# Feed-forward stage: the LayerNorm offset, first normalisation and residual add move to GpSimd, and the four compute engines' window order is rearranged

A Trainium2 kernel in raw Bass, reviewed for correctness before it was run.

## The reference

~~~python
import numpy as np
import jax
import jax.numpy as jnp
def _softmax(x, axis=-1):
    return jax.nn.softmax(x, axis=axis)
def _gelu(x):
    return jax.nn.gelu(x, approximate=True)
def _silu(x):
    return jax.nn.silu(x)
def _sigmoid(x):
    return jax.nn.sigmoid(x)
def _layernorm(x, axis=-1, eps=1e-05):
    m = jnp.mean(x, axis=axis, keepdims=True)
    v = jnp.var(x, axis=axis, keepdims=True)
    return (x - m) / jnp.sqrt(v + eps)
def _scatter_add(tgt, idx, src, axis=0):
    return tgt.at[idx].add(src)
def _segment_sum(src, seg, n):
    return jax.ops.segment_sum(src, seg, n)
kernel_name = 'mk_sandwich_d1_jaxref_r4_d85eda'
def setup_inputs(seed: int=0):
    np.random.seed(seed)
    _w = jnp.asarray
    def _L0_attn_setup():
        import jax, jax.numpy as jnp
        import numpy as np
        import math
        B, L, D, N2 = (8, 1024, 256, 32)
        def s4d_kernel(log_dt, log_A_real, A_imag, C_real, C_imag, length):
            dt = jnp.exp(log_dt)[:, None]
            A = -jnp.exp(log_A_real) + 1j * A_imag
            dtA = A * dt
            C = (C_real + 1j * C_imag) * (jnp.exp(dtA) - 1.0) / A
            t = jnp.arange(length, dtype=jnp.float32)
            vand = jnp.exp(dtA[:, :, None] * t)
            K = 2.0 * jnp.einsum('dn,dnl->dl', C, vand).real
            return K
        key = jax.random.key(seed)
        ks = jax.random.split(key, 6)
        x = jax.random.normal(ks[0], (B, L, D), dtype=jnp.float32)
        log_dt = jax.random.uniform(ks[1], (D,), minval=math.log(0.001), maxval=math.log(0.1)).astype(jnp.float32)
        log_A_real = jnp.log(0.5 * jnp.ones((D, N2), jnp.float32))
        A_imag = math.pi * jnp.broadcast_to(jnp.arange(N2, dtype=jnp.float32), (D, N2))
        C_real = jax.random.normal(ks[2], (D, N2), dtype=jnp.float32)
        C_imag = jax.random.normal(ks[3], (D, N2), dtype=jnp.float32)
        W = jax.random.normal(ks[4], (D, D), dtype=jnp.float32) / jnp.sqrt(jnp.float32(D))
        b = jax.random.normal(ks[5], (D,), dtype=jnp.float32) * 0.01
        return dict(x=x, log_dt=log_dt, log_A_real=log_A_real, A_imag=A_imag, C_real=C_real, C_imag=C_imag, W=W, b=b)
    _L0_attn_in = _L0_attn_setup()
    def _L0_ffn_setup():
        import jax, jax.numpy as jnp
        import numpy as np
        NUM_EXPERTS = 8
        D_MODEL = 256
        D_FF = 1024
        BATCH, SEQ = (2, 1024)
        key = jax.random.key(seed)
        k_x, k_w1, k_w2 = jax.random.split(key, 3)
        x = jax.random.normal(k_x, (BATCH, SEQ, D_MODEL), dtype=jnp.float32)
        w1 = jax.random.normal(k_w1, (NUM_EXPERTS, D_MODEL, D_FF), dtype=jnp.float32) * (1.0 / np.sqrt(D_MODEL))
        b1 = jnp.zeros((NUM_EXPERTS, D_FF), dtype=jnp.float32)
        w2 = jax.random.normal(k_w2, (NUM_EXPERTS, D_FF, D_MODEL), dtype=jnp.float32) * (1.0 / np.sqrt(D_FF))
        b2 = jnp.zeros((NUM_EXPERTS, D_MODEL), dtype=jnp.float32)
        return {'x': x, 'w1': w1, 'b1': b1, 'w2': w2, 'b2': b2}
    _L0_ffn_in = _L0_ffn_setup()
    _d = {'L0_attn_x': _L0_attn_in['x'], 'L0_attn_log_dt': _L0_attn_in['log_dt'], 'L0_attn_log_A_real': _L0_attn_in['log_A_real'], 'L0_attn_A_imag': _L0_attn_in['A_imag'], 'L0_attn_C_real': _L0_attn_in['C_real'], 'L0_attn_C_imag': _L0_attn_in['C_imag'], 'L0_attn_W': _L0_attn_in['W'], 'L0_attn_b': _L0_attn_in['b'], 'L0_ffn_w1': _L0_ffn_in['w1'], 'L0_ffn_b1': _L0_ffn_in['b1'], 'L0_ffn_w2': _L0_ffn_in['w2'], 'L0_ffn_b2': _L0_ffn_in['b2']}
    _x0 = _d['L0_attn_x']
    _d['L0_attn_x'] = jax.random.normal(jax.random.fold_in(jax.random.key(seed), 1), (8, 1024, 256), dtype=_x0.dtype)
    del _x0
    return _d
def reference(L0_attn_x, L0_attn_log_dt, L0_attn_log_A_real, L0_attn_A_imag, L0_attn_C_real, L0_attn_C_imag, L0_attn_W, L0_attn_b, L0_ffn_w1, L0_ffn_b1, L0_ffn_w2, L0_ffn_b2):
    def _L0_attn_ref(x, log_dt, log_A_real, A_imag, C_real, C_imag, W, b):
        import jax, jax.numpy as jnp
        import numpy as np
        import math
        B, L, D, N2 = (8, 1024, 256, 32)
        def s4d_kernel(log_dt, log_A_real, A_imag, C_real, C_imag, length):
            dt = jnp.exp(log_dt)[:, None]
            A = -jnp.exp(log_A_real) + 1j * A_imag
            dtA = A * dt
            C = (C_real + 1j * C_imag) * (jnp.exp(dtA) - 1.0) / A
            t = jnp.arange(length, dtype=jnp.float32)
            vand = jnp.exp(dtA[:, :, None] * t)
            K = 2.0 * jnp.einsum('dn,dnl->dl', C, vand).real
            return K
        Bb, Ll, Dd = x.shape
        K = s4d_kernel(log_dt, log_A_real, A_imag, C_real, C_imag, Ll)
        n_fft = 2 * Ll
        x_t = jnp.transpose(x, (0, 2, 1))
        k_f = jnp.fft.rfft(K, n=n_fft)
        x_f = jnp.fft.rfft(x_t, n=n_fft)
        y = jnp.fft.irfft(x_f * k_f[None], n=n_fft)[:, :, :Ll]
        y = jnp.transpose(y, (0, 2, 1))
        y = jax.nn.gelu(y, approximate=False)
        return y @ W.T + b
    def _L0_ffn_ref(x, w1, b1, w2, b2):
        import jax, jax.numpy as jnp
        import numpy as np
        NUM_EXPERTS = 8
        D_MODEL = 256
        D_FF = 1024
        BATCH, SEQ = (2, 1024)
        B, S, D = x.shape
        E = w1.shape[0]
        T = B * S // E
        tokens = x.reshape(E, T, D)
        h = jnp.einsum('etd,edf->etf', tokens, w1) + b1[:, None, :]
        h = jax.nn.gelu(h)
        y = jnp.einsum('etf,efd->etd', h, w2) + b2[:, None, :]
        return y.reshape(B, S, D)
    x = L0_attn_x
    x = x + _layernorm(_L0_attn_ref(_layernorm(x, axis=-1), L0_attn_log_dt, L0_attn_log_A_real, L0_attn_A_imag, L0_attn_C_real, L0_attn_C_imag, L0_attn_W, L0_attn_b), axis=-1)
    x = x + _layernorm(_L0_ffn_ref(_layernorm(x, axis=-1), L0_ffn_w1, L0_ffn_b1, L0_ffn_w2, L0_ffn_b2), axis=-1)
    return x
_drawn_inputs = setup_inputs
def setup_inputs(seed=0):
    import zlib
    import numpy as np
    out = dict(_drawn_inputs(seed))
    spreads = {'L0_attn_log_A_real': (-0.6931471824645996, 0.2),
     'L0_ffn_b1': (0.0, 0.1),
     'L0_ffn_b2': (0.0, 0.1)}
    factors = {'L0_attn_b': 5.985}
    for name, (base, spread) in spreads.items():
        noise = np.random.default_rng([zlib.crc32(name.encode()), seed]).standard_normal(out[name].shape)
        drawn = base * np.exp(spread * noise) if base else spread * noise
        out[name] = jnp.asarray(drawn.astype(out[name].dtype))
    for name, factor in factors.items():
        out[name] = (out[name] * factor).astype(out[name].dtype)
    return out
~~~

## The kernel before

This version passed the check below.

Parts that the change does not touch are left out, as marked.

~~~python
from contextlib import ExitStack
import concourse.bass as bass
from concourse import mybir
F32 = mybir.dt.float32
F16 = mybir.dt.float16
I32 = mybir.dt.int32
ALU = mybir.AluOpType
ACT = mybir.ActivationFunctionType
P = 128
B, L, D = 8, 1024, 256
N = 32
E, F = 8, 1024
C = L // P
CB = C * B
SB = (C - 1) * B
J = P // N
Q = D // J
T = P + 1
GQ = 8
GC = GQ * J
G = Q // GQ
KD = D // P
KF = F // P
ST = 4
EPS = 1e-5
PI = 3.14159265358979
TWO_PI = 6.283185
INV_2PI = 0.15915494309189535
PI_HI, PI_LO = 6.28125, 0.0019353071795864769
LN2_HI, LN2_LO = 0.693359375, -2.12194440054690583e-4
EXP_STEPS = 15
MAGIC = 12582912.0
Y_SCALE, W_SCALE = 64.0, 64.0
C_ID, C_REV, C_POW, C_MASK = 0, P, 2 * P, 2 * P + T
C_END = C_MASK + GQ * GC
def mixer_prologue(nc, io, sh):
    with ExitStack() as ctx:
        def sb(name, shape, dt=F32):
            return ctx.enter_context(nc.sbuf_tensor(name, shape, dt))
        def sem(name):
            return ctx.enter_context(nc.semaphore(name))
# ... lines 42 to 53 left out
        ps = ctx.enter_context(nc.psum_tensor("psP", [P, 6, Q], F32))
# ... lines 55 to 63 left out
        def _(sp):
# ... lines 65 to 69 left out
            for b in range(B):
                sp.wait_ge(x_free, b + 1)
                sp.dma_start(xraw[:, b % 2], io["x"][b].rearrange("(c p) d -> p c d", p=P)).then_inc(x_in[b % 2], 16)
            sp.wait_ge(cst, 1)
            sp.dma_start(io["kpad"].rearrange("(h p) t -> p h t", p=P)[:, :, P:2 * P], zeros[:]).then_inc(pad_done, 16)
# ... lines 75 to 95 left out
        @block.gpsimd
        def _(pool):
            pool.memset(zeros[:], 0.0).then_inc(cst, 1)
            with pool.Fori(0, B // 2) as i:
                for p in range(2):
                    pool.wait_ge(var_ready, 2 * i + p + 2)
                    pool.tensor_tensor(rstd[:, p], small[:, p, 4], minus_half[:], ALU.pow).then_inc(rstd_ready, 1)
            pool.wait_ge(par_ready, 1)
            with pool.Fori(0, G // 2) as i:
                for p in range(2):
                    pool.wait_ge(e_done, 2 * i + p + 1)
                    alpha = sh["modes"][:, 0, bass.ds((2 * i + p) * GQ, GQ)].unsqueeze(2).broadcast_to([P, GQ, T])
                    pool.tensor_tensor(earg[:, p], tcol.unsqueeze(1).broadcast_to([P, GQ, T]), alpha,
                                       ALU.mult).then_inc(earg_ready, 1)
        @block.vector
        def _(dve):
# ... lines 112 to 183 left out
            with dve.Fori(0, B // 2) as i:
                for p in range(2):
                    b = 2 * i + p
                    dve.wait_ge(x_in[p], 16 * i + 16)
                    for c in range(C):
                        last = dve.bn_stats(stats[:, p, c, :], xraw[:, p, c, :])
                    last.then_inc(stat_step, 1)
                    dve.wait_ge(stat_step, 7 * b + 1)
                    s = [stats[:, p, :, k] for k in range(6)]
                    tt(small[:, p, 0], s[1], s[4], ALU.add).then_inc(stat_step, 1)
                    tt(small[:, p, 1], s[1], s[4], ALU.subtract).then_inc(stat_step, 1)
                    tt(small[:, p, 2], s[2], s[5], ALU.add).then_inc(stat_step, 1)
                    dve.wait_ge(stat_step, 7 * b + 4)
                    ts(small[:, p, 5], small[:, p, 0], 0.5, None, ALU.mult).then_inc(stat_step, 1)
                    stt(out=small[:, p, 3], in0=small[:, p, 1], scalar=0.25, in1=small[:, p, 1],
                        op0=ALU.mult, op1=ALU.mult).then_inc(stat_step, 1)
                    ts(small[:, p, 2], small[:, p, 2], 1.0 / D, EPS, ALU.mult, ALU.add).then_inc(stat_step, 1)
                    dve.wait_ge(stat_step, 7 * b + 7)
                    tt(small[:, p, 4], small[:, p, 2], small[:, p, 3], ALU.add).then_inc(var_ready, 1)
                for p in range(2):
                    b = 2 * i + p
# ... lines 205 to 210 left out
def mixer_groups(nc, io, sh):
    with ExitStack() as ctx:
        def sb(name, shape, dt=F32):
            return ctx.enter_context(nc.sbuf_tensor(name, shape, dt))
        def psum(name, shape, dt=F32):
            return ctx.enter_context(nc.psum_tensor(name, shape, dt))
        def sem(name):
            return ctx.enter_context(nc.semaphore(name))
# ... lines 219 to 250 left out
        GL = J
# ... lines 252 to 277 left out
        @block.gpsimd
        def _(pool):
            def feed(g, p):
                if not (isinstance(g, int) and g < 2):
                    pool.wait_ge(k_done, g - 1)
                for k in range(2):
                    pool.tensor_tensor(weights[:, p, k], mask, over(mode(2 + k, g), GC), ALU.mult).then_inc(w_ready, 1)
            pool.memset(half_pi[:], PI / 2).then_inc(cst, 1)
            feed(0, 0)
            feed(1, 1)
# ... lines 288 to 291 left out
        def _(act):
# ... lines 293 to 300 left out
            def evacuate(g):
                if not isinstance(g, int) or g > 0:
                    act.wait_ge(z_ready, 2 * g)
                for k in range(4):
# ... lines 305 to 307 left out
                act.wait_ge(k_done, g + 1)
                if not isinstance(g, int) or g > 0:
                    act.wait_ge(k_stored, 16 * g)
                act.activation(ksb[:], psK[0:GC, 0:P], ACT.Copy).then_inc(k_copied, 1)
            def stage(g, p):
                if not isinstance(g, int) or g > 0:
                    act.wait_ge(y_ready, J * g)
                act.activation(xg[:, p], sh["xn"][:, bass.ds(g * GC, GC), :], ACT.Copy).then_inc(x_staged, 1)
# ... lines 316 to 339 left out
        def _(pe):
            def feed(g, p):
# ... lines 342 to 349 left out
                for q in range(GQ):
                    for k in range(2):
                        last = pe.matmul(psK[0:GC, 0:P], weights[:, p, k, q], table[:, p, k, q, 0:P],
                                         start=(q == 0 and k == 0), stop=(q == GQ - 1 and k == 1))
                last.then_inc(k_done, 1)
                pe.wait_ge(x_staged, g + 1)
                pe.wait_ge(tin_ready, 4 * g + 5)
                for h in range(2):
                    if not isinstance(g, int) or g > 0:
                        pe.wait_ge(z_step, 8 * g - 3 + 3 * h)
                    for q in range(GQ // 2):
# ... lines 361 to 367 left out
            def body(g, p, last_group):
# ... lines 369 to 378 left out
                for q in range(GQ):
                    for k in range(2):
                        for j in range(J):
                            last = pe.matmul(psY[:, j, q, B:CB], table[N * j:N * j + N, p, k, q, 0:P],
                                             z[N * j:N * j + N, q, k], start=False, stop=(k == 1),
                                             skip_group_check=True)
                            if q == GQ - 1 and k == 1:
                                last.then_inc(y_ready, 1)
            pe.sem_inc(toep_used, 1)
# ... lines 388 to 391 left out
        def _(dve):
            tt, ts, stt = dve.tensor_tensor, dve.tensor_scalar, dve.scalar_tensor_tensor
            def phases(g):
                tt(turns[:], tcol.unsqueeze(1).broadcast_to([P, GQ, T]), over(mode(1, g), T),
                   ALU.mult).then_inc(frac_step, 1)
                dve.wait_ge(frac_step, 3 * g + 1)
                ts(rounded[:], turns[:], MAGIC, None, ALU.add).then_inc(frac_step, 1)
                dve.wait_ge(frac_step, 3 * g + 2)
                if not isinstance(g, int) or g > 0:
                    dve.wait_ge(trig_step, 3 * g - 1)
                stt(out=frac[:], in0=rounded[:], scalar=MAGIC, in1=turns[:], op0=ALU.subtract,
                    op1=ALU.subtract).then_inc(frac_step, 1)
            def tables(g, p):
                dve.wait_ge(trig_step, 3 * g + 3)
                if not isinstance(g, int) or g > 0:
                    dve.wait_ge(y_ready, J * g)
                mag = sh["mag"][:, bass.ds(g * GQ, GQ), :]
# ... lines 409 to 411 left out
                last_power = table[:, p, 1, :, P:P + 1]
                ts(carry[:, p, :, 0:1], last_power, 1.0, None, ALU.mult).then_inc(carry_step, 1)
                ts(carry[:, p, :, 1:2], last_power, -1.0, None, ALU.mult).then_inc(carry_step, 1)
            def states(g, p):
                ts(dd[:, :, 0:1], mode(4, g).unsqueeze(2), 1.0, None, ALU.mult).then_inc(z_step, 1)
                ts(dd[:, :, 1:2], mode(4, g).unsqueeze(2), -1.0, None, ALU.mult).then_inc(z_step, 1)
                dve.wait_ge(z_step, 8 * g + 2)
                half = GQ // 2
                for h in range(2):
# ... lines 421 to 430 left out
                    dve.wait_ge(y_ready, J * g + J)
                    tt(z[:, rows], za[:, rows], zb[:, rows], ALU.add).then_inc(z_step, 1)
                dve.wait_ge(z_step, 8 * g + 8)
                dve.wait_ge(carry_step, 2 * g + 2)
# ... lines 435 to 440 left out
                for c in range(1, C - 1):
                    tt(a4[:, :, :, c], zc[:, :, :, c - 1], re, ALU.mult).then_inc(rec_step, 1)
                    tt(b4[:, :, :, c], zc[:, :, ::-1, c - 1], im, ALU.mult).then_inc(rec_step, 1)
                    dve.wait_ge(rec_step, n + 4 * c - 2)
                    tt(a4[:, :, :, c], a4[:, :, :, c], b4[:, :, :, c], ALU.add).then_inc(rec_step, 1)
                    dve.wait_ge(rec_step, n + 4 * c - 1)
                    tt(zc[:, :, :, c], zc[:, :, :, c], a4[:, :, :, c], ALU.add).then_inc(rec_step, 1)
                    dve.wait_ge(rec_step, n + 4 * c)
            def remainders(g):
                for j in range(J):
                    dve.wait_ge(hi_done, J * g + j + 1)
                    part = y16[:, bass.ds(g * GC, GC)].rearrange("p (q j) k c -> p j q k c", j=J)[:, j]
                    stt(out=part[:, :, 1], in0=gl[:, j], scalar=Y_SCALE, in1=part[:, :, 0],
                        op0=ALU.mult, op1=ALU.subtract).then_inc(lo_done, 1)
            def body(g, p, last):
                if not last:
                    phases(g + 1)
                if not isinstance(g, int) or g > 0:
                    remainders(g - 1)
                if not last:
                    tables(g + 1, 1 - p)
                states(g, p)
            dve.sem_inc(lo_done, GL)
            phases(0)
            tables(0, 0)
            groups(dve, body)
            remainders(G - 1)
def feed_forward(nc, io, sh):
    S = B * L // (ST * P)
    PAIRS = ST // 2
    LN_STEPS = 9
    TERMS = ((0, 0), (0, 1), (1, 0))
    with ExitStack() as ctx:
        def sb(name, shape, dt=F32):
            return ctx.enter_context(nc.sbuf_tensor(name, shape, dt))
        def psum(name, shape, dt=F32):
            return ctx.enter_context(nc.psum_tensor(name, shape, dt))
        def sem(name):
            return ctx.enter_context(nc.semaphore(name))
        wp_raw = sb("wp_raw", [P, KD, D])
        wp = sb("wp", [P, 2, KD, D], F16)
        w1_raw = sb("w1_raw", [P, KD, F])
        w2_raw = sb("w2_raw", [P, KF, D])
        w1 = sb("w1", [P, 2, 2, KD, F], F16)
        w2 = sb("w2", [P, 2, 2, KF, D], F16)
        bias = sb("bias", [P, D])
        b1_raw = sb("b1_raw", [E * KF, P])
        b1 = sb("b1", [P, E * KF])
        b1_now = sb("b1_now", [P, 2, KF])
        b2 = sb("b2", [P, E, D])
        id16 = sb("id16", [P, P], F16)
        rev16 = sb("rev16", [P, P], F16)
        xres = sb("xres", [P, 4, ST, D])
        yT = sb("yT", [P, 2, KD, 2, P], F16)
        z = sb("zproj", [P, ST, D])
        hin = sb("hin", [P, ST, D])
        hin16 = sb("hin16", [P, 2, ST, D], F16)
        hT = sb("hT", [P, 2, 2, KD, ST, P], F16)
        a32 = sb("a32", [P, 2, ST * P])
        a16 = sb("a16", [P, 2, KF, ST * P], F16)
        ff = sb("ff", [P, 2, ST, D])
        NA, NX, NB = range(3)
        stats = sb("stats_c", [P, 3, ST, 6])
        small = sb("small_c", [P, 3, 4, ST])
        var = sb("var", [P, 3, ST])
        rstd = sb("rstd_c", [P, 3, ST])
        nmr = sb("nmr", [P, 3, ST])
        minus_half = sb("minus_half_c", [P, ST])
        ps_yT = psum("ps_yT", [P, 2, KD, 2, P])
        ps_z = psum("ps_z", [P, 2, D])
        ps_hT = psum("ps_hT", [P, 2, KD, 2, P], F16)
        ps_a = psum("ps_a", [P, 2, ST * P])
        ps_f = psum("ps_f", [P, PAIRS, 2, D])
        start_in, w1_in, w2_in, x_in, stored = (
            sem("start_in"), sem("w1_in"), sem("w2_in"), [sem(f"x_in_c{k}") for k in range(4)],
            [sem("stored0"), sem("stored1")])
        cst, b1_ready, id_done, turned_w, wp_hi, wp_lo, w1_hi, w1_lo, w2_hi, w2_lo = (
            sem("cst_c"), sem("b1_ready"), sem("id_done"), sem("turned_w"), sem("wp_hi"), sem("wp_lo"), sem("w1_hi"), sem("w1_lo"), sem("w2_hi"),
            sem("w2_lo"))
        yT_ready, yT_done, z_ready, hT_ready, hT_done = (
            sem("yT_ready"), sem("yT_done"), sem("z_ready_c"), sem("hT_ready"), sem("hT_done"))
        a_ready, a_hi, a_lo, f_ready = sem("a_ready"), sem("a_hi"), sem("a_lo"), sem("f_ready")
        ln_step, ln_var, ln_rstd, ln_nmr, ln_done = (
            [sem(f"{n}{k}") for k in range(3)] for n in ("ln_step", "ln_var", "ln_rstd", "ln_nmr", "ln_done"))
        x1_done, hin_hi, hin_lo, out_ready = sem("x1_done"), sem("hin_hi"), sem("hin_lo"), sem("out_ready")
        y16 = sh["xn"][:].bitcast(F16).rearrange("p d (k c) -> p d k c", k=2)
        ident = sh["const"][:, C_ID:C_ID + P]
        def windows(body):
# ... lines 529 to 535 left out
            return run
        def known(s, least):
            return not isinstance(s, int) or s >= least
        def there(s):
            return not isinstance(s, int) or s < S
        def expert(s, k, ahead=0):
            if isinstance(s, int):
                return (s + ahead) // 2
            return (s - k) // 2 + (k + ahead) // 2
        block = ctx.enter_context(nc.Block())
        @block.sync
        def _(sp):
# ... lines 548 to 551 left out
            def load_x(s, k):
                sp.dma_start(xres[:, k], io["x"].rearrange("b (u t p) d -> (b u) p t d", p=P, t=ST)[bass.ds(s, 1)]
                             .rearrange("o p t d -> p (o t) d")).then_inc(x_in[k], 16)
            def store(s, k):
                sp.wait_ge(out_ready, s + 1)
                sp.dma_start(io["out"].rearrange("b (u t p) d -> (b u) p t d", p=P, t=ST)[bass.ds(s, 1)]
                             .rearrange("o p t d -> p (o t) d"), ff[:, k % 2]).then_inc(stored[k % 2], 16)
            sp.dma_start(wp_raw[:], io["W"].rearrange("(k p) d -> p k d", p=P)).then_inc(start_in, 16)
            sp.dma_start(b1_raw[:], io["b1"].rearrange("e (k p) -> (e k) p", p=P)).then_inc(start_in, 16)
# ... lines 561 to 570 left out
            def body(s, k):
                if known(s, 1):
                    store(s - 1, k - 1)
                if there(s + 3):
                    load_x(s + 3, (k + 3) % 4)
                e = expert(s, k)
                if k % 2 == 0 and (not isinstance(s, int) or e + 1 < E):
                    sp.wait_ge(w2_lo, e + 1)
                    load_w2(e + 1)
                if k % 2 == 1 and (not isinstance(s, int) or e + 2 < E):
                    sp.wait_ge(w1_lo, e + 2)
                    load_w1(e + 2)
            windows(body)(sp)
            store(S - 1, (S - 1) % 4)
            for p in range(2):
                sp.wait_ge(stored[p], 16 * (S // 2))
        @block.gpsimd
        def _(pool):
            pool.memset(minus_half[:], -0.5).then_inc(cst, 1)
            pool.wait_ge(cst, 1)
            def power(n, s):
                pool.wait_ge(ln_var[n], s + 1)
                pool.tensor_tensor(rstd[:, n], var[:, n], minus_half[:], ALU.pow).then_inc(ln_rstd[n], 1)
            def finish(s, k):
                pool.wait_ge(ln_done[NB], s + 1)
                pool.tensor_tensor(ff[:, k % 2], ff[:, k % 2], xres[:, k], ALU.add).then_inc(out_ready, 1)
            def body(s, k):
                if there(s + 1):
                    power(NA, s + 1)
                if known(s, 1):
                    power(NB, s - 1)
                if there(s + 1):
                    power(NX, s + 1)
                if known(s, 1):
                    finish(s - 1, (k - 1) % 4)
            power(NA, 0)
            power(NX, 0)
            windows(body)(pool)
            power(NB, S - 1)
            finish(S - 1, (S - 1) % 4)
        @block.scalar
        def _(act):
            def evacuate_yT(s, t):
                act.wait_ge(yT_ready, ST * s + t + 1)
                if known(s, 1) or t >= 2:
                    act.wait_ge(z_ready, PAIRS * s + t // 2)
                act.activation(yT[:, t % 2], ps_yT[:, t % 2], ACT.Copy).then_inc(yT_done, 1)
            def normalise(n, s, out, data, tiles=ST):
                act.wait_ge(ln_nmr[n], s + 1)
                for t in range(ST):
                    last = act.activation(out[:, t], data[:, t], ACT.Identity, scale=rstd[:, n, t:t + 1],
                                          bias=nmr[:, n, t:t + 1])
                last.then_inc(ln_done[n], 1)
            def hidden(s, k, f):
                act.wait_ge(a_ready, KF * s + f + 1)
                if k % 2 == 0 and f == 0:
                    act.wait_ge(b1_ready, expert(s, k) + 1)
                b = b1_now[:, k // 2, f:f + 1]
                act.activation(a16[:, 0, f], ps_a[:, f % 2], ACT.Gelu_apprx_tanh, scale=1.0 / W_SCALE, bias=b)
                if known(s, 1) or f >= 2:
                    act.wait_ge(a_lo, KF * s + f - 1)
                act.activation(a32[:, f % 2], ps_a[:, f % 2], ACT.Gelu_apprx_tanh, scale=1.0 / W_SCALE,
                               bias=b).then_inc(a_hi, 1)
            def split_w1(e, ep):
                act.wait_ge(w1_in, 16 * e + 16)
                act.activation(w1[:, ep, 0], w1_raw[:], ACT.Copy, scale=W_SCALE).then_inc(w1_hi, 1)
            def split_w2(e, ep):
                act.wait_ge(w2_in, 16 * e + 16)
                act.activation(w2[:, ep, 0], w2_raw[:], ACT.Copy, scale=W_SCALE).then_inc(w2_hi, 1)
            def body(s, k):
                for f in range(KF):
                    hidden(s, k, f)
                    if f == 1 and there(s + 1):
                        normalise(NA, s + 1, z, z)
                    if f == 2 and known(s, 1):
                        normalise(NB, s - 1, ff[:, (k - 1) % 2], ff[:, (k - 1) % 2])
                    if f == 5 and there(s + 1):
                        normalise(NX, s + 1, hin, xres[:, (k + 1) % 4])
                e = expert(s, k)
                if k % 2 == 0 and (not isinstance(s, int) or e + 1 < E):
                    split_w1(e + 1, (k // 2 + 1) % 2)
                if k % 2 == 1 and (not isinstance(s, int) or e + 1 < E):
                    split_w2(e + 1, (k // 2 + 1) % 2)
                if there(s + 2):
                    for t in range(ST):
                        evacuate_yT(s + 2, t)
            act.wait_ge(turned_w, 1)
            act.activation(wp[:, 0], ps_a[:, 0].rearrange("p (k e) -> p k e", k=KD), ACT.Copy, scale=W_SCALE)\
                .then_inc(wp_hi, 1)
            for t in range(ST):
                evacuate_yT(0, t)
            normalise(NA, 0, z, z)
            split_w1(0, 0)
            split_w2(0, 0)
            normalise(NX, 0, hin, xres[:, 0])
            for t in range(ST):
                evacuate_yT(1, t)
            windows(body)(act)
            normalise(NB, S - 1, ff[:, (S - 1) % 2], ff[:, (S - 1) % 2])
        @block.tensor
        def _(pe):
            def turn_y(s, k, t):
                if known(s, 1) or t >= 2:
                    pe.wait_ge(yT_done, ST * s + t - 1)
                e = expert(s, k)
                c = (k % 2) * ST + t
                for h in range(KD):
                    for part in range(2):
                        tile = y16[:, h * P:(h + 1) * P, part, bass.ds(c * B + e, 1)].rearrange("p d o -> p (d o)")
                        last = pe.matmul(ps_yT[:, t % 2, h, part], tile, rev16[:], start=True, stop=True)
                last.then_inc(yT_ready, 1)
            def project(s, r):
                if known(s, 1) or r == 1:
                    pe.wait_ge(ln_step[NA], LN_STEPS * s + 1 if r == 1 else LN_STEPS * s - LN_STEPS + 3)
                for t in range(2):
                    pe.wait_ge(yT_done, ST * s + 2 * r + t + 1)
                    n = 0
                    for wk, yk in TERMS:
# ... lines 689 to 692 left out
            def turn_h(s, r):
                pe.wait_ge(hin_lo, s + 1)
                if known(s, 1) or r == 1:
                    pe.wait_ge(hT_done, PAIRS * s + r)
                for t in range(2):
# ... lines 698 to 701 left out
            def layer1(s, k, f):
                ep = k // 2
                if known(s, 1) or f >= 2:
                    pe.wait_ge(a_hi, KF * s + f - 1)
                n = 0
                for wk, xk in TERMS:
# ... lines 708 to 711 left out
                last.then_inc(a_ready, 1)
            def layer2(s, k, t):
                ep = k // 2
                if t % 2 == 0 and (known(s, 1)):
                    pe.wait_ge(ln_step[NB], LN_STEPS * s - LN_STEPS + t + 1)
                for f in range(KF):
                    if t == 0:
                        pe.wait_ge(a_lo, KF * s + f + 1)
                    for n, (wk, ak) in enumerate(TERMS):
                        last = pe.matmul(ps_f[:, t // 2, t % 2], a16[:, ak, f, t * P:(t + 1) * P], w2[:, ep, wk, f],
                                         start=(f == 0 and n == 0), stop=(f == KF - 1 and n == 2))
                if t % 2 == 1:
                    last.then_inc(f_ready, 1)
            def body(s, k):
                pe.wait_ge(hT_done, PAIRS * s + PAIRS)
                if k % 2 == 0:
                    pe.wait_ge(w1_lo, expert(s, k) + 1)
                for f in range(KF):
                    layer1(s, k, f)
                if k % 2 == 0:
                    pe.wait_ge(w2_lo, expert(s, k) + 1)
                nxt, nk, far, fk = s + 1, (k + 1) % 4, s + 2, (k + 2) % 4
                layer2(s, k, 0)
                if there(far):
                    turn_y(far, fk, 0)
                    turn_y(far, fk, 1)
                layer2(s, k, 1)
                if there(nxt):
                    turn_h(nxt, 0)
                if there(far):
                    project(far, 0)
                layer2(s, k, 2)
                if there(far):
                    turn_y(far, fk, 2)
                    turn_y(far, fk, 3)
                if there(nxt):
                    turn_h(nxt, 1)
                layer2(s, k, 3)
                if there(far):
                    project(far, 1)
            pe.wait_ge(start_in, 16 * (3 + E))
            for h in range(KD):
                for k in range(KD):
                    last = pe.transpose(ps_a[:, 0, h * D + k * P:h * D + (k + 1) * P], wp_raw[:, k, h * P:(h + 1) * P], ident)
            last = pe.transpose(ps_a[:, 1, 0:E * KF], b1_raw[:], ident[0:E * KF, 0:E * KF])
            last.then_inc(turned_w, 1)
            pe.wait_ge(id_done, 2)
            turn_y(0, 0, 0)
            turn_y(0, 0, 1)
            pe.wait_ge(wp_lo, 2)
            project(0, 0)
            turn_y(0, 0, 2)
            turn_y(0, 0, 3)
            project(0, 1)
            turn_y(1, 1, 0)
            turn_y(1, 1, 1)
            turn_h(0, 0)
            project(1, 0)
            turn_y(1, 1, 2)
            turn_y(1, 1, 3)
            turn_h(0, 1)
            project(1, 1)
            windows(body)(pe)
        @block.vector
        def _(dve):
            tt, ts, stt = dve.tensor_tensor, dve.tensor_scalar, dve.scalar_tensor_tensor
            def biased(n, s, r, out, data, scale, b):
                stt(out=out[:, 2 * r:2 * r + 2], in0=data, scalar=scale, in1=b.unsqueeze(1).broadcast_to([P, 2, D]),
                    op0=ALU.mult, op1=ALU.add).then_inc(ln_step[n], 1)
                dve.wait_ge(ln_step[n], LN_STEPS * s + 2 * r + 1)
                for t in range(2 * r, 2 * r + 2):
                    last = dve.bn_stats(stats[:, n, t], out[:, t])
                last.then_inc(ln_step[n], 1)
            def variance(n, s):
                st = [stats[:, n, :, k] for k in range(6)]
                sm = [small[:, n, k] for k in range(4)]
                dve.wait_ge(ln_step[n], LN_STEPS * s + 4)
                tt(sm[0], st[1], st[4], ALU.add).then_inc(ln_step[n], 1)
                tt(sm[1], st[1], st[4], ALU.subtract).then_inc(ln_step[n], 1)
                tt(sm[2], st[2], st[5], ALU.add).then_inc(ln_step[n], 1)
                dve.wait_ge(ln_step[n], LN_STEPS * s + 7)
                stt(out=sm[3], in0=sm[1], scalar=0.25, in1=sm[1], op0=ALU.mult, op1=ALU.mult).then_inc(ln_step[n], 1)
                ts(sm[2], sm[2], 1.0 / D, EPS, ALU.mult, ALU.add).then_inc(ln_step[n], 1)
                dve.wait_ge(ln_step[n], LN_STEPS * s + 9)
                tt(var[:, n], sm[2], sm[3], ALU.add).then_inc(ln_var[n], 1)
            def offset(n, s):
                dve.wait_ge(ln_rstd[n], s + 1)
                stt(out=nmr[:, n], in0=small[:, n, 0], scalar=-0.5, in1=rstd[:, n], op0=ALU.mult,
                    op1=ALU.mult).then_inc(ln_nmr[n], 1)
            def z_pair(s, r):
                dve.wait_ge(z_ready, PAIRS * s + r + 1)
                if r == 0 and known(s, 1):
                    dve.wait_ge(x1_done, s)
                biased(NA, s, r, z, ps_z[:], 1.0 / (Y_SCALE * W_SCALE), bias[:])
            def f_pair(s, k, r):
                dve.wait_ge(f_ready, PAIRS * s + r + 1)
                if r == 0 and known(s, 2):
                    dve.wait_ge(stored[k % 2], stored_count(s, k))
                e = expert(s, k)
                biased(NB, s, r, ff[:, k % 2], ps_f[:, r], 1.0 / W_SCALE, b2[:, bass.ds(e, 1)].rearrange("p o d -> p (o d)"))
            def stored_count(s, k):
                return 16 * (s // 2) if isinstance(s, int) else 8 * (s - k % 2)
            def residual(s, k):
                dve.wait_ge(ln_done[NA], s + 1)
                dve.wait_ge(x_in[k], 16 * (s // 4) + 16 if isinstance(s, int) else 4 * (s - k) + 16)
                tt(xres[:, k], xres[:, k], z[:], ALU.add).then_inc(x1_done, 1)
                dve.wait_ge(x1_done, s + 1)
                for t in range(ST):
                    last = dve.bn_stats(stats[:, NX, t], xres[:, k, t])
                last.then_inc(ln_step[NX], 4)
                variance(NX, s)
            def split_h(s):
                dve.wait_ge(ln_done[NX], s + 1)
                if known(s, 1):
                    dve.wait_ge(hT_ready, PAIRS * s)
                ts(hin16[:, 0], hin[:], 1.0, None, ALU.mult).then_inc(hin_hi, 1)
                dve.wait_ge(hin_hi, s + 1)
                tt(hin16[:, 1], hin[:], hin16[:, 0], ALU.subtract).then_inc(hin_lo, 1)
            def evacuate_h(s, k, r):
                dve.wait_ge(hT_ready, PAIRS * s + r + 1)
                for h in range(KD):
                    last = dve.tensor_copy(
                        hT[:, k % 2, :, h, 2 * r:2 * r + 2], ps_hT[:, :, h].rearrange("p t k n -> p k t n"))
                last.then_inc(hT_done, 1)
            def lower(s, f):
                dve.wait_ge(a_hi, KF * s + f + 1)
                tt(a16[:, 1, f], a32[:, f % 2], a16[:, 0, f], ALU.subtract).then_inc(a_lo, 1)
            def split_w(e, ep, w, raw, hi, lo):
                dve.wait_ge(hi, e + 1)
                stt(out=w[:, ep, 1], in0=raw[:], scalar=W_SCALE, in1=w[:, ep, 0], op0=ALU.mult,
                    op1=ALU.subtract).then_inc(lo, 1)
            def next_b1(e, ep):
                ts(b1_now[:, ep], b1[:, bass.ds(e * KF, KF)], 1.0, None, ALU.mult).then_inc(b1_ready, 1)
            def body(s, k):
                nxt, nk, far, fk = s + 1, (k + 1) % 4, s + 2, (k + 2) % 4
                lower(s, 0)
                if there(nxt):
                    z_pair(nxt, 1)
                    variance(NA, nxt)
                if known(s, 1):
                    f_pair(s - 1, (k - 1) % 4, 1)
                    variance(NB, s - 1)
                lower(s, 1)
                if there(nxt):
                    offset(NA, nxt)
                if known(s, 1):
                    offset(NB, s - 1)
                lower(s, 2)
                lower(s, 3)
                if there(nxt):
                    residual(nxt, nk)
                lower(s, 4)
                if there(nxt):
                    offset(NX, nxt)
                lower(s, 5)
                lower(s, 6)
                if there(nxt):
                    split_h(nxt)
                lower(s, 7)
                e = expert(s, k)
                if k % 2 == 0 and (not isinstance(s, int) or e + 1 < E):
                    split_w(e + 1, (k // 2 + 1) % 2, w1, w1_raw, w1_hi, w1_lo)
                if k % 2 == 1 and (not isinstance(s, int) or e + 1 < E):
                    split_w(e + 1, (k // 2 + 1) % 2, w2, w2_raw, w2_hi, w2_lo)
                    next_b1(e + 1, (k // 2 + 1) % 2)
                if there(nxt):
                    evacuate_h(nxt, nk, 0)
                if there(far):
                    z_pair(far, 0)
                f_pair(s, k, 0)
                if there(nxt):
                    evacuate_h(nxt, nk, 1)
            ts(id16[:], ident, 1.0, None, ALU.mult).then_inc(id_done, 1)
            ts(rev16[:], sh["const"][:, C_REV:C_REV + P], 1.0, None, ALU.mult).then_inc(id_done, 1)
            dve.wait_ge(turned_w, 1)
            dve.tensor_copy(b1[:], ps_a[:, 1, 0:E * KF]).then_inc(wp_lo, 1)
            dve.wait_ge(wp_hi, 1)
            stt(out=wp[:, 1], in0=ps_a[:, 0].rearrange("p (k e) -> p k e", k=KD), scalar=W_SCALE, in1=wp[:, 0],
                op0=ALU.mult, op1=ALU.subtract).then_inc(wp_lo, 1)
            z_pair(0, 0)
            z_pair(0, 1)
            variance(NA, 0)
            offset(NA, 0)
            dve.wait_ge(wp_lo, 2)
            next_b1(0, 0)
            split_w(0, 0, w1, w1_raw, w1_hi, w1_lo)
            split_w(0, 0, w2, w2_raw, w2_hi, w2_lo)
            residual(0, 0)
            offset(NX, 0)
            split_h(0)
            evacuate_h(0, 0, 0)
            z_pair(1, 0)
            evacuate_h(0, 0, 1)
            windows(body)(dve)
            f_pair(S - 1, (S - 1) % 4, 1)
            variance(NB, S - 1)
            offset(NB, S - 1)
def sandwich(nc, io):
    with ExitStack() as ctx:
        sh = {"const": ctx.enter_context(nc.sbuf_tensor("constants", [P, C_END], F32)),
              "xn": ctx.enter_context(nc.sbuf_tensor("xn", [P, D, CB], F32))}
        with ExitStack() as mixer:
            sh["mag"] = mixer.enter_context(nc.sbuf_tensor("magnitudes", [P, Q, T], F32))
            sh["modes"] = mixer.enter_context(nc.sbuf_tensor("modes", [P, 6, Q], F32))
            mixer_prologue(nc, io, sh)
            mixer_groups(nc, io, sh)
        feed_forward(nc, io, sh)
_INS = ["L0_attn_x", "L0_attn_log_dt", "L0_attn_log_A_real", "L0_attn_A_imag", "L0_attn_C_real", "L0_attn_C_imag",
        "L0_attn_W", "L0_attn_b", "L0_ffn_w1", "L0_ffn_b1", "L0_ffn_w2", "L0_ffn_b2"]
def kernel(**inputs):
    import numpy as _np
    import concourse.bacc as _bacc
# ... lines 924 to 927 left out
    for name in _INS:
        a = _np.ascontiguousarray(inputs[name])
        arrays[f"in_{name}_dram"] = a
        io[name.split("_", 2)[2]] = nc.dram_tensor(
# ... lines 932 to 942 left out
    io["const"] = nc.dram_tensor("in_const_dram", const.shape, _mybir.dt.float32, kind="ExternalInput").ap()
    io["kpad"] = nc.dram_tensor("kpad", [D, 2 * P], _mybir.dt.float32, kind="Internal").ap()
    io["out"] = nc.dram_tensor("out_0_dram", [B, L, D], _mybir.dt.float32, kind="ExternalOutput").ap()
# ... lines 946 to 949 left out
~~~

## The change

The change takes layer-norm work off VectorE and ScalarE. GpSimd now computes the offset `nmr` right after `rstd`, and it also normalises `z` and adds the residual into `xres`. VectorE pre-scales the mean sum by -0.5 inside `variance`, so `LN_STEPS` grows from 9 to 10. The PE, ScalarE and VectorE bodies are reordered so that ScalarE's hidden-layer loop runs without interruptions and projection, transpose and normalisation work fills the second-layer phase.

~~~diff
--- before.py
+++ after.py
@@ -467,9 +467,9 @@
             remainders(G - 1)
 def feed_forward(nc, io, sh):
     S = B * L // (ST * P)
     PAIRS = ST // 2
-    LN_STEPS = 9
+    LN_STEPS = 10
     TERMS = ((0, 0), (0, 1), (1, 0))
     with ExitStack() as ctx:
         def sb(name, shape, dt=F32):
             return ctx.enter_context(nc.sbuf_tensor(name, shape, dt))
@@ -590,21 +590,34 @@
             pool.wait_ge(cst, 1)
             def power(n, s):
                 pool.wait_ge(ln_var[n], s + 1)
                 pool.tensor_tensor(rstd[:, n], var[:, n], minus_half[:], ALU.pow).then_inc(ln_rstd[n], 1)
+                pool.wait_ge(ln_rstd[n], s + 1)
+                pool.tensor_tensor(nmr[:, n], small[:, n, 0], rstd[:, n], ALU.mult).then_inc(ln_nmr[n], 1)
+            def residual(s, k):
+                pool.wait_ge(ln_nmr[NA], s + 1)
+                for t in range(ST):
+                    last = pool.tensor_scalar(z[:, t], z[:, t], rstd[:, NA, t:t + 1], nmr[:, NA, t:t + 1],
+                                              ALU.mult, ALU.add)
+                last.then_inc(ln_done[NA], 1)
+                pool.wait_ge(ln_done[NA], s + 1)
+                pool.wait_ge(x_in[k], 16 * (s // 4) + 16 if isinstance(s, int) else 4 * (s - k) + 16)
+                pool.tensor_tensor(xres[:, k], xres[:, k], z[:], ALU.add).then_inc(x1_done, 1)
             def finish(s, k):
                 pool.wait_ge(ln_done[NB], s + 1)
                 pool.tensor_tensor(ff[:, k % 2], ff[:, k % 2], xres[:, k], ALU.add).then_inc(out_ready, 1)
             def body(s, k):
                 if there(s + 1):
                     power(NA, s + 1)
+                    residual(s + 1, (k + 1) % 4)
                 if known(s, 1):
                     power(NB, s - 1)
                 if there(s + 1):
                     power(NX, s + 1)
                 if known(s, 1):
                     finish(s - 1, (k - 1) % 4)
             power(NA, 0)
+            residual(0, 0)
             power(NX, 0)
             windows(body)(pool)
             power(NB, S - 1)
             finish(S - 1, (S - 1) % 4)
@@ -614,9 +627,9 @@
                 act.wait_ge(yT_ready, ST * s + t + 1)
                 if known(s, 1) or t >= 2:
                     act.wait_ge(z_ready, PAIRS * s + t // 2)
                 act.activation(yT[:, t % 2], ps_yT[:, t % 2], ACT.Copy).then_inc(yT_done, 1)
-            def normalise(n, s, out, data, tiles=ST):
+            def normalise(n, s, out, data):
                 act.wait_ge(ln_nmr[n], s + 1)
                 for t in range(ST):
                     last = act.activation(out[:, t], data[:, t], ACT.Identity, scale=rstd[:, n, t:t + 1],
                                           bias=nmr[:, n, t:t + 1])
@@ -639,28 +652,28 @@
                 act.activation(w2[:, ep, 0], w2_raw[:], ACT.Copy, scale=W_SCALE).then_inc(w2_hi, 1)
             def body(s, k):
                 for f in range(KF):
                     hidden(s, k, f)
-                    if f == 1 and there(s + 1):
-                        normalise(NA, s + 1, z, z)
-                    if f == 2 and known(s, 1):
-                        normalise(NB, s - 1, ff[:, (k - 1) % 2], ff[:, (k - 1) % 2])
-                    if f == 5 and there(s + 1):
-                        normalise(NX, s + 1, hin, xres[:, (k + 1) % 4])
+                if there(s + 2):
+                    evacuate_yT(s + 2, 0)
+                    evacuate_yT(s + 2, 1)
+                if known(s, 1):
+                    normalise(NB, s - 1, ff[:, (k - 1) % 2], ff[:, (k - 1) % 2])
+                if there(s + 1):
+                    normalise(NX, s + 1, hin, xres[:, (k + 1) % 4])
+                if there(s + 2):
+                    evacuate_yT(s + 2, 2)
+                    evacuate_yT(s + 2, 3)
                 e = expert(s, k)
                 if k % 2 == 0 and (not isinstance(s, int) or e + 1 < E):
                     split_w1(e + 1, (k // 2 + 1) % 2)
                 if k % 2 == 1 and (not isinstance(s, int) or e + 1 < E):
                     split_w2(e + 1, (k // 2 + 1) % 2)
-                if there(s + 2):
-                    for t in range(ST):
-                        evacuate_yT(s + 2, t)
             act.wait_ge(turned_w, 1)
             act.activation(wp[:, 0], ps_a[:, 0].rearrange("p (k e) -> p k e", k=KD), ACT.Copy, scale=W_SCALE)\
                 .then_inc(wp_hi, 1)
             for t in range(ST):
                 evacuate_yT(0, t)
-            normalise(NA, 0, z, z)
             split_w1(0, 0)
             split_w2(0, 0)
             normalise(NX, 0, hin, xres[:, 0])
             for t in range(ST):
@@ -727,27 +740,26 @@
                 if k % 2 == 0:
                     pe.wait_ge(w1_lo, expert(s, k) + 1)
                 for f in range(KF):
                     layer1(s, k, f)
-                if k % 2 == 0:
-                    pe.wait_ge(w2_lo, expert(s, k) + 1)
                 nxt, nk, far, fk = s + 1, (k + 1) % 4, s + 2, (k + 2) % 4
-                layer2(s, k, 0)
                 if there(far):
                     turn_y(far, fk, 0)
                     turn_y(far, fk, 1)
+                if k % 2 == 0:
+                    pe.wait_ge(w2_lo, expert(s, k) + 1)
+                layer2(s, k, 0)
                 layer2(s, k, 1)
+                if there(far):
+                    project(far, 0)
+                    turn_y(far, fk, 2)
+                    turn_y(far, fk, 3)
+                layer2(s, k, 2)
                 if there(nxt):
                     turn_h(nxt, 0)
-                if there(far):
-                    project(far, 0)
-                layer2(s, k, 2)
-                if there(far):
-                    turn_y(far, fk, 2)
-                    turn_y(far, fk, 3)
+                layer2(s, k, 3)
                 if there(nxt):
                     turn_h(nxt, 1)
-                layer2(s, k, 3)
                 if there(far):
                     project(far, 1)
             pe.wait_ge(start_in, 16 * (3 + E))
             for h in range(KD):
@@ -791,14 +803,11 @@
                 tt(sm[2], st[2], st[5], ALU.add).then_inc(ln_step[n], 1)
                 dve.wait_ge(ln_step[n], LN_STEPS * s + 7)
                 stt(out=sm[3], in0=sm[1], scalar=0.25, in1=sm[1], op0=ALU.mult, op1=ALU.mult).then_inc(ln_step[n], 1)
                 ts(sm[2], sm[2], 1.0 / D, EPS, ALU.mult, ALU.add).then_inc(ln_step[n], 1)
-                dve.wait_ge(ln_step[n], LN_STEPS * s + 9)
+                ts(sm[0], sm[0], -0.5, None, ALU.mult).then_inc(ln_step[n], 1)
+                dve.wait_ge(ln_step[n], LN_STEPS * s + 10)
                 tt(var[:, n], sm[2], sm[3], ALU.add).then_inc(ln_var[n], 1)
-            def offset(n, s):
-                dve.wait_ge(ln_rstd[n], s + 1)
-                stt(out=nmr[:, n], in0=small[:, n, 0], scalar=-0.5, in1=rstd[:, n], op0=ALU.mult,
-                    op1=ALU.mult).then_inc(ln_nmr[n], 1)
             def z_pair(s, r):
                 dve.wait_ge(z_ready, PAIRS * s + r + 1)
                 if r == 0 and known(s, 1):
                     dve.wait_ge(x1_done, s)
@@ -810,12 +819,9 @@
                 e = expert(s, k)
                 biased(NB, s, r, ff[:, k % 2], ps_f[:, r], 1.0 / W_SCALE, b2[:, bass.ds(e, 1)].rearrange("p o d -> p (o d)"))
             def stored_count(s, k):
                 return 16 * (s // 2) if isinstance(s, int) else 8 * (s - k % 2)
-            def residual(s, k):
-                dve.wait_ge(ln_done[NA], s + 1)
-                dve.wait_ge(x_in[k], 16 * (s // 4) + 16 if isinstance(s, int) else 4 * (s - k) + 16)
-                tt(xres[:, k], xres[:, k], z[:], ALU.add).then_inc(x1_done, 1)
+            def x1_statistics(s, k):
                 dve.wait_ge(x1_done, s + 1)
                 for t in range(ST):
                     last = dve.bn_stats(stats[:, NX, t], xres[:, k, t])
                 last.then_inc(ln_step[NX], 4)
@@ -846,41 +852,34 @@
                 nxt, nk, far, fk = s + 1, (k + 1) % 4, s + 2, (k + 2) % 4
                 lower(s, 0)
                 if there(nxt):
                     z_pair(nxt, 1)
+                lower(s, 1)
+                if there(nxt):
                     variance(NA, nxt)
+                lower(s, 2)
                 if known(s, 1):
                     f_pair(s - 1, (k - 1) % 4, 1)
+                lower(s, 3)
+                if known(s, 1):
                     variance(NB, s - 1)
-                lower(s, 1)
+                for f in range(4, KF):
+                    lower(s, f)
                 if there(nxt):
-                    offset(NA, nxt)
-                if known(s, 1):
-                    offset(NB, s - 1)
-                lower(s, 2)
-                lower(s, 3)
-                if there(nxt):
-                    residual(nxt, nk)
-                lower(s, 4)
-                if there(nxt):
-                    offset(NX, nxt)
-                lower(s, 5)
-                lower(s, 6)
-                if there(nxt):
-                    split_h(nxt)
-                lower(s, 7)
+                    x1_statistics(nxt, nk)
                 e = expert(s, k)
                 if k % 2 == 0 and (not isinstance(s, int) or e + 1 < E):
                     split_w(e + 1, (k // 2 + 1) % 2, w1, w1_raw, w1_hi, w1_lo)
                 if k % 2 == 1 and (not isinstance(s, int) or e + 1 < E):
                     split_w(e + 1, (k // 2 + 1) % 2, w2, w2_raw, w2_hi, w2_lo)
                     next_b1(e + 1, (k // 2 + 1) % 2)
                 if there(nxt):
-                    evacuate_h(nxt, nk, 0)
+                    split_h(nxt)
                 if there(far):
                     z_pair(far, 0)
                 f_pair(s, k, 0)
                 if there(nxt):
+                    evacuate_h(nxt, nk, 0)
                     evacuate_h(nxt, nk, 1)
             ts(id16[:], ident, 1.0, None, ALU.mult).then_inc(id_done, 1)
             ts(rev16[:], sh["const"][:, C_REV:C_REV + P], 1.0, None, ALU.mult).then_inc(id_done, 1)
             dve.wait_ge(turned_w, 1)
@@ -890,23 +889,20 @@
                 op0=ALU.mult, op1=ALU.subtract).then_inc(wp_lo, 1)
             z_pair(0, 0)
             z_pair(0, 1)
             variance(NA, 0)
-            offset(NA, 0)
             dve.wait_ge(wp_lo, 2)
             next_b1(0, 0)
             split_w(0, 0, w1, w1_raw, w1_hi, w1_lo)
             split_w(0, 0, w2, w2_raw, w2_hi, w2_lo)
-            residual(0, 0)
-            offset(NX, 0)
+            x1_statistics(0, 0)
             split_h(0)
             evacuate_h(0, 0, 0)
             z_pair(1, 0)
             evacuate_h(0, 0, 1)
             windows(body)(dve)
             f_pair(S - 1, (S - 1) % 4, 1)
             variance(NB, S - 1)
-            offset(NB, S - 1)
 def sandwich(nc, io):
     with ExitStack() as ctx:
         sh = {"const": ctx.enter_context(nc.sbuf_tensor("constants", [P, C_END], F32)),
               "xn": ctx.enter_context(nc.sbuf_tensor("xn", [P, D, CB], F32))}
~~~

## The check

The check is the build for the chip, then a run in the instruction-level simulator with its race detector on. The run must end, and the outputs must be finite and agree with the reference within bounds. The ways it can end:

A. it passes
B. a data race: two accesses to the same memory (SBUF, PSUM or DRAM) that nothing orders, a PSUM bank conflict among them
C. a semaphore race: a wait that different increments can meet, or an increment or clear that is not ordered with a wait and can change what the wait sees
D. deadlock or hang: instructions wait on each other for ever, whether the build finds the cycle, the simulator stops, or the run times out
E. NaN or inf turns up in an output or on the way
F. wrong values: finite, but they differ from the reference by more than the check allows
G. a read of memory that was never written or still holds another tile's data, or an access out of bounds
H. the build refuses the kernel: no space, an operand or instruction that the hardware rules do not allow, or a check of the builder such as low-precision accumulation
I. the chip stops the program with an error

## The review, before the run

Here S = 16, PAIRS = 2, KF = 8. The last windows use integer `s`, so `there(16)` is false in body(15).

**`ln_step` counts.** `biased` gives 2+2 (or NX gives 4 at once), the three sums reach 7, and `sm[3]`, `sm[2]` and the new `sm[0]` scale reach 10. This matches `LN_STEPS = 10` and the wait for `+ 10`. The PE waits `+ 1`, `+ 3` and `+ t + 1` still name the evacuating `stt`. Safe.

**Numerics.** `sm[0]` becomes minus the mean before `ln_var` rises, so `nmr = small[:, n, 0] * rstd` is right. Safe.

**`z`, `xres`.** Pool touches `z` after `ln_var[NA]`. The next `z_pair(.., 0)` waits `x1_done`. Pool's own read-after-write pairs wait on `ln_rstd`, `ln_nmr` and `ln_done[NA]`. The `x_in` wait moved to Pool with the same count. `load_x` reuses a slot only after `out_ready`. Safe.

**`yT`, `ps_yT`, `ps_z`.** `evacuate_yT(far, 2)` needs z_ready 2·far+1 from `project(far, 0)`, which comes before `turn_y(far, 2)`. `project(far, 1)` waits for the pair-0 `stt`. Safe.

**`ps_hT`, `hin16`, `ps_f`, `a16`.** `turn_h(nxt, 1)` needs hT_done 2s+3, which `evacuate_h(nxt, nk, 0)` supplies. `split_h` waits hT_ready 2(s+1). `layer2` at t = 0 and 2 waits for the same pair's `stt` of the window before. Safe.

**Deadlock.** The longest chain in window s is: variance(NA, s+1), Pool residual, `x1_statistics`, power(NX), ScalarE normalise(NX), `split_h`, `turn_h`. DVE's `split_w` waits for ScalarE's split, which follows `evacuate_yT(far, 2..3)`. Those need only layer2(s, 0..1) and `project(far, 0)`, whose inputs DVE has already produced. The startup order also closes. No cycle found.

**`rstd`, `nmr`.** For NB, Pool overwrites them only after `finish` of the window before waited `ln_done[NB]`. For NX, `ln_var[NX]` follows `split_h`, which waited `ln_done[NX]`. For NA, Pool waited on its own `ln_done[NA]`. Safe.

**`small[:, n, 0]` and `var[:, n]`: written by DVE, read by Pool.** This deserves the least trust. The removed `offset` made DVE wait `ln_rstd[n]` before the next `variance(n, ..)`, and it read `small` on DVE itself. Now Pool reads both tensors, and the reuse must be ordered indirectly.
- NA: the next `z_pair(.., 0)` waits `x1_done`, which follows `ln_nmr[NA]`. Safe.
- NX: `split_h(s)` waits `ln_done[NX]`, after ScalarE's wait on `ln_nmr[NX]`. Safe.
- NB, inner windows: `variance(NB, s)` runs in body(s+1). In body(s), `split_h(s+1)` waits for normalise(NX, s+1), which ScalarE issues after normalise(NB, s-1) has waited `ln_nmr[NB]` ≥ s. This orders it by way of ScalarE.
- NB, tail: body(15) has no `split_h`, because `if there(nxt)` is false. DVE signals `ln_var[NB]` = 15 in variance(NB, 14), and Pool's power(NB, 14) then reads `var[:, NB]` and `small[:, NB, 0]`.

Before variance(NB, 15) overwrites both, DVE waits only on these:
- `a_hi` up to 128. ScalarE raises it before normalise(NB, 14), which now follows all eight `hidden` calls.
- `f_ready` 31 and 32. PE body(15) waits only on hT_done, a_hi, a_lo and `ln_step[NB]` 141 and 143.
- `stored[1]` ≥ 112. That is seven odd stores, through window 13, and window 13's `finish` ran in Pool body(14).
- Its own `ln_step[NB]`.

None of these follows Pool's two power(NB, 14) instructions. So `tt(sm[0], st[1], st[4], ALU.add)` for window 15 is unordered with Pool's `nmr` read of window 14. The last `tt(var[:, n], ...)` is likewise unordered with Pool's `ALU.pow` read. Layer 2 gives a wide margin in time, so values would probably be right, but no semaphore closes the pair. A detector that follows ordering rather than timing will report it.

**Build.** The Pool operands are all SBUF fp32 with [P,1] scalars, and no PSUM is touched. No objection found.

Chances: A 0.19, B 0.71, C 0.02, D 0.03, E 0.01, F 0.01, G 0.01, H 0.02, I 0.00.

Forecast: B

## The result

The version failed with a data race.

~~~text
RaceCondition: Single-core race (core 0)
WRITE(small_c) without proper synchronization with prior op READ(small_c) which is Pool instruction #232, but this WRITE is only synchronized with Pool instructions through #230.
Prior Instruction I-2834 :  PL TensorTensor wait:S[ln_rstd2]>=15 out=[dt.float32@nmr_set+8:[[12, 128], [1, 4]]] in=[dt.float32@small_c_set+32:[[48, 128], [1, 4]], dt.float32@rstd_c_set+8:[[12, 128], [1, 4]]] op=AluOpType.mult  update:S[ln_nmr2]++1
Current Instruction I-6887 : DVE TensorTensor wait:S[ln_step2]>=154 out=[dt.float32@small_c_set+32:[[48, 128], [1, 4]]] in=[dt.float32@stats_c_set+49:[[72, 128], [6, 4]], dt.float32@stats_c_set+52:[[72, 128], [6, 4]]] op=AluOpType.add  update:S[ln_step2]++1
~~~

## The repair

A later version passed the same check. Against the failing version:

~~~diff
--- before.py
+++ after.py
@@ -588,22 +588,21 @@
         def _(pool):
             pool.memset(minus_half[:], -0.5).then_inc(cst, 1)
             pool.wait_ge(cst, 1)
             def power(n, s):
                 pool.wait_ge(ln_var[n], s + 1)
                 pool.tensor_tensor(rstd[:, n], var[:, n], minus_half[:], ALU.pow).then_inc(ln_rstd[n], 1)
                 pool.wait_ge(ln_rstd[n], s + 1)
                 pool.tensor_tensor(nmr[:, n], small[:, n, 0], rstd[:, n], ALU.mult).then_inc(ln_nmr[n], 1)
             def residual(s, k):
-                pool.wait_ge(ln_nmr[NA], s + 1)
                 for t in range(ST):
-                    last = pool.tensor_scalar(z[:, t], z[:, t], rstd[:, NA, t:t + 1], nmr[:, NA, t:t + 1],
-                                              ALU.mult, ALU.add)
+                    last = pool.tensor_scalar(z[:, t], z[:, t], small[:, NA, 0, t:t + 1], rstd[:, NA, t:t + 1],
+                                              ALU.add, ALU.mult)
                 last.then_inc(ln_done[NA], 1)
                 pool.wait_ge(ln_done[NA], s + 1)
                 pool.wait_ge(x_in[k], 16 * (s // 4) + 16 if isinstance(s, int) else 4 * (s - k) + 16)
                 pool.tensor_tensor(xres[:, k], xres[:, k], z[:], ALU.add).then_inc(x1_done, 1)
             def finish(s, k):
                 pool.wait_ge(ln_done[NB], s + 1)
                 pool.tensor_tensor(ff[:, k % 2], ff[:, k % 2], xres[:, k], ALU.add).then_inc(out_ready, 1)
             def body(s, k):
                 if there(s + 1):
@@ -791,18 +790,20 @@
                 stt(out=out[:, 2 * r:2 * r + 2], in0=data, scalar=scale, in1=b.unsqueeze(1).broadcast_to([P, 2, D]),
                     op0=ALU.mult, op1=ALU.add).then_inc(ln_step[n], 1)
                 dve.wait_ge(ln_step[n], LN_STEPS * s + 2 * r + 1)
                 for t in range(2 * r, 2 * r + 2):
                     last = dve.bn_stats(stats[:, n, t], out[:, t])
                 last.then_inc(ln_step[n], 1)
             def variance(n, s):
                 st = [stats[:, n, :, k] for k in range(6)]
                 sm = [small[:, n, k] for k in range(4)]
+                if known(s, 1):
+                    dve.wait_ge(ln_nmr[n], s)
                 dve.wait_ge(ln_step[n], LN_STEPS * s + 4)
                 tt(sm[0], st[1], st[4], ALU.add).then_inc(ln_step[n], 1)
                 tt(sm[1], st[1], st[4], ALU.subtract).then_inc(ln_step[n], 1)
                 tt(sm[2], st[2], st[5], ALU.add).then_inc(ln_step[n], 1)
                 dve.wait_ge(ln_step[n], LN_STEPS * s + 7)
                 stt(out=sm[3], in0=sm[1], scalar=0.25, in1=sm[1], op0=ALU.mult, op1=ALU.mult).then_inc(ln_step[n], 1)
                 ts(sm[2], sm[2], 1.0 / D, EPS, ALU.mult, ALU.add).then_inc(ln_step[n], 1)
                 ts(sm[0], sm[0], -0.5, None, ALU.mult).then_inc(ln_step[n], 1)
                 dve.wait_ge(ln_step[n], LN_STEPS * s + 10)
~~~

## Which parts matter

Each of these was run through the same check:

- only the part of the repair at lines 597 to 600 (from `pool.wait_ge(ln_nmr[NA], s + 1)`) of the failing version: failed with a data race, as before
- only the part of the repair at lines 800 to 800 (from `dve.wait_ge(ln_step[n], LN_STEPS * s + 4)`) of the failing version: passed the check

## Why

**The fault.** The change moved the read of `small[:, n, 0]` from VectorE to GpSimd and added no wait for the way back. The new reader is in `power`:

`pool.tensor_tensor(nmr[:, n], small[:, n, 0], rstd[:, n], ALU.mult).then_inc(ln_nmr[n], 1)`

The next writer is in `variance` on VectorE:

`tt(sm[0], st[1], st[4], ALU.add).then_inc(ln_step[n], 1)`

Before the change, `offset` read `small` on VectorE and began with `dve.wait_ge(ln_rstd[n], s + 1)`. It ran before the next `variance` of the same norm. The reader of `small` was then VectorE itself, and its wait also covered GpSimd's read of `var`. The change deleted `offset`.

**The message decoded.**
- `small` is `[P, 3, 4, ST]`, so `small_c_set+32` is n = 2 (NB), k = 0.
- The write waits for `ln_step2` ≥ 154 = 10·15 + 4, so it is the `sm[0]` sum of `variance(NB, 15)`.
- The read waits for `ln_rstd2` ≥ 15, so it is the `nmr` product of `power(NB, 14)`.

**Why only the last window.** For earlier windows an indirect path orders the pair. In body(s), `split_h(s + 1)` waits for `ln_done[NX]`. ScalarE raises that in `normalise(NX, s + 1)`, which follows `normalise(NB, s - 1)` and its wait for `ln_nmr[NB]` ≥ s. So `variance(NB, s)` in body(s + 1) comes after GpSimd's read.

In body(15) `there(nxt)` is false, so there is no `split_h`. Between `variance(NB, 14)` and `variance(NB, 15)` VectorE waits for these:
- `a_hi`, up to 128. ScalarE raises it in the `hidden` calls, which now all precede `normalise(NB, 14)`.
- `f_ready` 31 and 32. They depend on PE work that waits for nothing after GpSimd's read.
- `stored[1]` ≥ 112 = 7·16. It covers odd stores through window 13 and so GpSimd's `finish(13)`, not `power(NB, 14)`.
- its own `ln_step[NB]`.

This agrees with the tool: VectorE is synchronised with GpSimd only up to an instruction before the read.

**The repair.** The cure is at line 800 of the failing version, where two lines are added ahead of the first `ln_step` wait in `variance`:

`if known(s, 1):`
`dve.wait_ge(ln_nmr[n], s)`

`ln_nmr[n]` reaches s only when `power(n, s - 1)` has finished its `nmr` product. That product itself waited for `ln_rstd[n]`, so the `pow` that reads `var[:, n]` is finished too. The wait therefore closes both reuses before `variance(n, s)` writes either tensor. It is a real ordering edge and does not merely quiet the detector. Applied alone, it passed the check.

The edit at lines 597 to 600 is unrelated. It drops the `ln_nmr[NA]` wait and computes `(z + small) * rstd` in place of `z * rstd + nmr`. That is the same normalisation, since `small[:, NA, 0]` then holds minus the mean. Alone it failed with a data race as before, because it touches NA only and orders nothing for NB.

**Not settled.** The report names only `small_c`. That the final `tt(var[:, n], ...)` was also unordered with GpSimd's `pow` read follows from the code, and no message shows it. By the code NA and NX already had an ordering path, so a wait for NB alone, or in the tail alone, should be enough; not run.

## On a chip

Possibly, but harm is unlikely at the usual timing: the Trainium skill's "Trainium Architecture — The Big Picture" says that engines are ordered only by semaphores and that unsynchronised access to the same memory is a real hazard. If GpSimd were late, window 14's `nmr` would be built from window 15's sums and its output rows would be wrong. By the code VectorE's write must wait for all 96 layer-2 matmuls of window 15 while GpSimd's read needs no more than `ln_var[NB]`, its own `pow` and earlier GpSimd work, so the margin is wide but no line guarantees it; no chip run is shown.

## The review in hindsight

The review was right, and the report names the pair it predicted: the window-15 `tt(sm[0], st[1], st[4], ALU.add)` against GpSimd's window-14 `nmr` read.

The deciding step was to ask, for each norm separately, what replaced the wait of the deleted `offset`. NA and NX were closed by `x1_done` and `split_h`. For NB the review found that the ordering ran through ScalarE's program order and `split_h`, and did not stop there. It carried that path to the last trip: "body(15) has no `split_h`, because `if there(nxt)` is false."

It then listed every VectorE wait left in the tail, those on other engines with their values: `a_hi` 128, `f_ready` 31 and 32, `stored[1]` 112. It showed that each can be met without `power(NB, 14)`. The `stored[1]` count mattered most, since of these waits it follows the latest GpSimd work, and that is window 13's `finish`, ahead of `power(NB, 14)`.

Its second claim, the same gap on `var`, is supported by the code but not named by the tool. No real flaw in the argument.

## What to carry to other kernels

When a read moves to another engine, the order between that reader and the buffer's next writer can be lost; look for the wait that tells the writer the new reader has finished. If the order rests on a chain through other work, follow that chain into the last trips, where guards such as `if there(nxt)` remove links. A direct wait on the reader's own semaphore ahead of the overwrite does not depend on the chain; here that wait alone passed the check.
